# A change to a kernel

A Trainium2 kernel in raw Bass. Each change is traced through the code before it is run; then its result is given, and at the end why.

## The inputs

From the reference program:

~~~python
kernel_name = 'mk_conv_seq_d2_conv_nchw64_r2_2a6a9c'
~~~

The reference program's inputs, by name, type and shape:

~~~text
x: float32 [8, 32, 128, 128]
L0_conv_conv_w: float32 [72, 32]
L0_conv_bn_gamma: float32 [72]
L0_conv_bn_beta: float32 [72]
L0_conv_bn_mean: float32 [72]
L0_conv_bn_var: float32 [72]
L0_conv_lamb_l: float32 [32]
L0_conv_lamb_h: float32 [32]
L0_conv_inside_all: float32 [32, 1, 1]
L1_conv_w1: float32 [32, 32, 20, 20]
~~~

## The kernel

This version passes the check below. Parts that the changes do not touch are left out, as marked.

~~~python
from contextlib import ExitStack
import numpy as np
import concourse.bass as bass
from concourse import mybir
N, C, H = 8, 32, 128
MODES = 20
GROUPS, TAPS = 8, 9
J, Q, S = 4, 3, 2
PHI = 6
B10 = 10
SLOTS = 16
KINDS = 32
FRQ = S * PHI
PLANE = FRQ * B10
NINT, NCOL, NROW = 2 * PLANE, 2 * FRQ * 8, S * 2 * 4 * B10
NCOEF = NINT + NCOL + NROW
NT = TAPS + 2
NTG = GROUPS * TAPS
NLOG = NTG + 2
TERMS = 6
BLURRED = 5
NCOLS = N + N - BLURRED
GRP = PHI * B10
HALF = 33
NW = 2 * HALF
NF = MODES + 1
TRIPLES = 12
BPAD = 32
REACH = 4
O_TW = 0
O_LH = O_TW + 2 * NW
O_TURN = O_LH + 3 * H
O_BT = O_TURN + S * Q * C
NINV = O_BT + N * N
O_ONE = 0
# ... lines 36 to 38 left out
O_SEL = O_M3 + C
NTAP = O_SEL + 128
P_L, P_H, P_IN = 0, C, 2 * C
P_GAMMA = 3 * C
P_BETA, P_MEAN, P_VAR = P_GAMMA + 1, P_GAMMA + 2, P_GAMMA + 3
NPAR = P_GAMMA + 4
# ... lines 45 to 47 left out
def column(s, b):
    return b if s == 0 else (MODES - b) % MODES
# ... lines 50 to 55 left out
def blur_matrix(n):
    k = gaussian()
    m = np.zeros((n, n))
    for o in range(n):
        for i in range(2 * REACH + 1):
            m[o, min(max(o + i - REACH, 0), n - 1)] += k[i]
    return m
# ... lines 63 to 70 left out
        for at in (0, 14):
# ... lines 72 to 96 left out
    for cl in range(4):
# ... lines 98 to 176 left out
def hartley_conv_kernel(nc, x, lt_in, t2_in, coef_in, basis_in, inv_in, tap_in, params, conv_wt, mix_w, out):
    fp32 = mybir.dt.float32
    ALU = mybir.AluOpType
    ACT = mybir.ActivationFunctionType
    AX = mybir.AxisListType
    HC = C // 2
    def view(ap, *dims):
        return bass.AP(tensor=ap.tensor, offset=ap.offset, ap=[ap.ap[0], *[list(d) for d in dims]])
    ctx = ExitStack()
    with ctx:
        def sb(name, shape):
            return ctx.enter_context(nc.sbuf_tensor(name, shape, fp32))
        def sem(name):
            return ctx.enter_context(nc.semaphore(name))
        RING = 3
# ... lines 192 to 198 left out
        par = sb("par", [NLOG, NPAR])
        conv_sb = sb("conv_sb", [C, NTG])
        w_sb = sb("w_sb", [128, S * GRP, C])
# ... lines 202 to 215 left out
        xht = sb("xht", [128, 2, PLANE])
        spread = sb("spread", [128, N, PLANE])
        acc = sb("acc", [128, N, PLANE])
        eo = sb("eo", [128, GRP, 3, N])
        eo_raw = sb("eo_raw", [128, N - BLURRED, GRP, 3])
        idle = sb("idle", [128, 256])
        mixin = sb("mixin", [128, GRP, 3, 4, NCOLS])
        mixed = sb("mixed", [Q * C, 2, S, 2, NCOLS, BPAD])
        modes = sb("modes", [128, 2, (HC + 2) * NF + 1])
        cols = sb("cols", [128, 2, TRIPLES, NW])
        rows = sb("rows", [128, 2, C // 2, 2, H])
        ps = ctx.enter_context(nc.psum_tensor("ps", [128, 8, 512], fp32))
        lt_here, t2_here, taps_here, coef_here, inv_here = map(
            sem, ("lt_here", "t2_here", "taps_here", "coef_here", "inv_here"))
# ... lines 230 to 233 left out
        logit_done, tanh_done, taps_done, sel_done, kb_done, coef_done = map(
            sem, ("logit_done", "tanh_done", "taps_done", "sel_done", "kb_done", "coef_done"))
        row_coef_done, row_step, row_done, col_step, terms_done, xht_done = map(
            sem, ("row_coef_done", "row_step", "row_done", "col_step", "terms_done", "xht_done"))
        spread_done, acc_done, eo_done, raw_done, raw_step = map(
            sem, ("spread_done", "acc_done", "eo_done", "raw_done", "raw_step"))
        zeroed, placed_act, placed_dve, mix_done, mixed_act, mixed_dve, shares_done = map(
            sem, ("zeroed", "placed_act", "placed_dve", "mix_done", "mixed_act", "mixed_dve", "shares_done"))
        gaps_zero, turned, modes_act, modes_dve, t_done, cols_act, cols_dve = map(
            sem, ("gaps_zero", "turned", "modes_act", "modes_dve", "t_done", "cols_act", "cols_dve"))
        f_done, rows_act, rows_dve = map(sem, ("f_done", "rows_act", "rows_dve"))
        out_done = [sem(f"out_done{i}") for i in range(2)]
        B_S2, B_COEF = 4, 6
        LOGIT, SELECT, QFN = 16, 16, 256
        B_TURN, B_T, B_F, B_MIX = 1, 3, (5, 6, 7), 4
        def inv(offset, *dims):
            return view(k_inv[:, offset:offset + 1], *dims)
        block = ctx.enter_context(nc.Block())
        CHUNKS = [(s, r, 6 if s == 0 else 5) for s in range(3) for r in range(2)]
        PLACED = (1, 1, 2, 2, 3, 3)
        ROUND = 3
        SHARES = {n: sum(1 for m in range(BLURRED, N) if blur_matrix(N)[n, m]) for n in range(N)}
        def shares_until(n):
            return sum(SHARES[i] for i in range(n + 1))
        @block.sync
        def _(sp):
            by_pair = x.rearrange("n (k g) h w -> n k (g h w)", g=2).rearrange("n k (q e) -> n q k e", e=2 * H)
            def load(n, hs):
                u = n % RING
                if n >= RING:
                    sp.wait_ge(s1_done, (n - RING) * 2 + hs + 1)
                for m in range(2):
                    k = slice(8 * m + 4 * hs, 8 * m + 4 * hs + 4)
                    sp.dma_start(x_ring[:, u, k, :, :].rearrange("q k r w -> q k (r w)"),
                                 by_pair[n, :, k, :]).then_inc(x_here[u][hs], 16)
            sp.dma_start(k_lt[:, :], lt_in).then_inc(lt_here, 16)
            load(0, 0)
            load(0, 1)
            sp.dma_start(k_t2[:, :, :, :].rearrange("p a s k -> p (a s k)"), t2_in).then_inc(t2_here, 16)
            load(1, 0)
            sp.dma_start(par[:, :], params).then_inc(taps_here, 16)
            sp.dma_start(conv_sb[:, :], conv_wt).then_inc(taps_here, 16)
            sp.dma_start(k_tap[:, :], tap_in).then_inc(taps_here, 16)
            load(1, 1)
            for quad in range(4):
                sp.dma_start(k_coef[32 * quad:32 * quad + NT, :], coef_in[quad]).then_inc(coef_here, 16)
            sp.dma_start(k_basis[:, :, :].rearrange("p f m -> p (f m)"), basis_in).then_inc(coef_here, 16)
            load(2, 0)
            load(2, 1)
            sp.dma_start(k_inv[:, :], inv_in).then_inc(inv_here, 16)
            part = S * GRP // 2
            for n in range(3, N):
                for hs in range(2):
                    load(n, hs)
                if n in (4, 5):
                    cut = slice((n - 4) * part, (n - 3) * part)
                    sp.dma_start(w_sb[:, cut, :], mix_w[:, cut, :]).then_inc(weights_here[n - 4], 16)
            out_pair = out.rearrange("n (k g) h w -> n k (g h w)", g=2).rearrange("n k (q e) -> n q k e", e=2 * H)
            for n in range(N):
                u = n % 2
                for s in range(3):
                    sp.wait_ge(rows_act, n * ROUND + PLACED[2 * s])
                    sp.wait_ge(rows_dve, n * ROUND + PLACED[2 * s])
                    sp.dma_start(out_pair[n, :, s:HC:3, :],
                                 rows[:, u, s:HC:3, :, :].rearrange("q k r w -> q k (r w)")
                                 ).then_inc(out_done[u], 16)
            for u in range(2):
                sp.wait_ge(out_done[u], 48 * (N // 2))
        @block.tensor
        def _(pe):
            mm = nc.tensor.matmul
            def keep_busy(count):
                for _ in range(count):
                    mm(ps[:, 0, 0:256], idle[:, 0:128], idle[:, :], start=True, stop=True)
            def stage1(n, hs, r):
                u = n % RING
                if r == 0:
                    pe.wait_ge(x_here[u][hs], 32 * (n // RING) + 32)
                    if n >= 1:
                        pe.wait_ge(y_done, 2 * n - 1 + hs)
                for m in range(2):
                    for g in range(2):
                        k = 8 * m + 4 * hs
                        last = mm(ps[64 * m:64 * m + 64, 2 * hs + g, :], k_lt[64 * g:64 * g + 64, 64 * r:64 * r + 64],
                                  x_ring[64 * g:64 * g + 64, u, k:k + 4, r, :], start=(r == 0), stop=(r == 1))
                if r == 1:
                    last.then_inc(s1_done, 1)
# ... lines 321 to 338 left out
            def logits(n):
                if n == 0:
                    pe.wait_ge(taps_here, 48)
                pe.wait_ge(d_done, n + 1)
                mm(ps[0:NTG, B_S2, LOGIT:LOGIT + 1], conv_sb[:, :], data[0:C, n % 2, 2, 0:1],
                   start=True, stop=True).then_inc(logit_done, 1)
            def select(n):
                pe.wait_ge(taps_done, n + 1)
                mm(view(ps[:, B_S2 + 1, SELECT:SELECT + 1], (32, 2), (1, HC)), k_tap[:, O_SEL:], taps_by_c[:, :],
                   start=True, stop=True).then_inc(sel_done, 1)
            def coefficients(n):
                if n == 0:
                    pe.wait_ge(coef_here, 80)
                pe.wait_ge(kb_done, n + 1)
                if n >= 1:
                    pe.wait_ge(terms_done, n)
                    pe.wait_ge(row_coef_done, n)
                for cl in range(4):
                    mm(ps[32 * cl:32 * cl + 32, B_COEF, 0:NINT], kb[32 * cl:32 * cl + NT, :],
                       k_coef[32 * cl:32 * cl + NT, 0:NINT], start=True, stop=True)
                for cl in range(4):
                    r = 32 * (cl ^ 1)
                    last = mm(ps[32 * cl:32 * cl + 32, B_COEF + 1, 0:NCOL + NROW], kb[r:r + NT, :],
                              k_coef[r:r + NT, NINT:], start=True, stop=True)
                last.then_inc(coef_done, 1)
            pe.wait_ge(idle_ready, 1)
            keep_busy(4)
# ... lines 366 to 373 left out
                if n >= 1:
                    stage2(n - 1)
                stage1(n, 1, 0)
                stage1(n, 1, 1)
                if n >= 1:
                    logits(n - 1)
            keep_busy(2)
            select(N - 2)
            stage2(N - 1)
            coefficients(N - 2)
            logits(N - 1)
            keep_busy(4)
            select(N - 1)
            keep_busy(2)
            coefficients(N - 1)
            keep_busy(8)
            pe.wait_ge(inv_here, 16)
            pe.wait_ge(terms_done, N)
            keep_busy(4)
            for half in weights_here:
                pe.wait_ge(half, 16)
            pe.wait_ge(zeroed, 2)
            pe.wait_ge(placed_act, 4)
            pe.wait_ge(placed_dve, 3)
            for hi in range(2):
                for bh in range(2):
                    for b in range(5 * bh, 5 * bh + 5):
                        for q in range(Q):
                            at = (b % 5) * 8 * NCOLS
                            grp = (hi * Q + q) * B10 + b
                            for s in range(S):
                                last = mm(ps[q * C:(q + 1) * C, B_MIX + 2 * hi + bh, at:at + 8 * NCOLS],
                                          w_sb[:, s * GRP + grp, :], mixin[:, grp, 1 - s:3 - s, :, :],
                                          start=(s == 0), stop=(s == 1))
                    last.then_inc(mix_done, 1)
            def turn(n):
                if n >= 2:
                    pe.wait_ge(modes_act, n - 1)
                    pe.wait_ge(modes_dve, n - 1)
                if SHARES[n]:
                    pe.wait_ge(shares_done, shares_until(n))
                for s in range(S):
                    for j in range(J):
                        here = [q for q in range(Q) if (Q * j + q <= MODES // 2 if s == 0
                                                        else 0 < Q * j + q < MODES // 2)]
                        a = Q * j + here[0] if s == 0 else MODES - (Q * j + here[-1])
                        first = here[0] if s == 0 else Q - 1 - here[-1]
                        size = len(here) * HC
                        for quad in range(4):
                            slot = a + quad % 2
                            at = O_TURN + (s * Q + first) * C + quad // 2 * HC
                            last = mm(ps[32 * quad:32 * quad + 32, B_TURN + n % 2, slot * HC:slot * HC + size],
                                      mixed[:, j % 2, s, j // 2, n, :],
                                      view(k_inv[0:Q * C, at:at + 1], (C, len(here)), (1, HC)),
                                      start=True, stop=True)
                last.then_inc(turned, 1)
            def await_modes(n):
                pe.wait_ge(modes_act, n + 1)
                pe.wait_ge(modes_dve, n + 1)
                if n >= 1:
                    pe.wait_ge(cols_act, n)
                    pe.wait_ge(cols_dve, n)
            def to_columns(n, u):
                for t in range(TRIPLES // 2):
                    first = 3 * t * NF
                    for half in range(2):
                        part = slice(64 * half, 64 * half + 64)
                        for kind in range(2):
                            at = O_TW + kind * NW
                            last = mm(ps[64 * kind:64 * kind + 64, B_T + half, t * NW:(t + 1) * NW],
                                      modes[part, u, first:first + 64], k_inv[part, at:at + NW],
                                      start=True, stop=True)
                        if t == TRIPLES // 2 - 1:
                            last.then_inc(t_done, 1)
            def to_rows(n, u, part, next_columns=False):
                if part == 0:
                    pe.wait_ge(cols_act, n + 1)
                    pe.wait_ge(cols_dve, n + 1)
                for k in range(3 * part, 3 * part + 3):
                    s, r, nt = CHUNKS[k]
                    if k >= 3:
                        pe.wait_ge(rows_dve if k % 2 == 0 else rows_act, n * ROUND + PLACED[k - 3])
                    elif n >= 1:
                        pe.wait_ge(rows_dve if k % 2 == 0 else rows_act, (n - 1) * ROUND + PLACED[k + 3])
                    if k == 2 and next_columns:
                        await_modes(n + 1)
                    for g in range(2):
                        last = mm(ps[64 * g:64 * g + 64, B_F[k % 3], 0:nt * NW],
                                  inv(O_LH + s * H + r * H // 2, (1, H // 2)),
                                  cols[:, u, 6 * g:6 * g + nt, :], start=True, stop=True)
                    last.then_inc(f_done, 1)
            pe.wait_ge(gaps_zero, 1)
            pe.wait_ge(mixed_dve, 2)
            pe.wait_ge(mixed_act, 2)
            turn(0)
            keep_busy(2)
            await_modes(0)
            to_columns(0, 0)
            turn(1)
            for n in range(N):
                to_rows(n, n % 2, 0, next_columns=n + 1 < N)
                if n + 1 < N:
                    to_columns(n + 1, (n + 1) % 2)
                if n + 2 < N:
                    turn(n + 2)
                to_rows(n, n % 2, 1)
        def place_modes(copy, half, n):
            part = slice(64 * half, 64 * half + 64)
            return copy(view(modes[part, n % 2, 0:1], (NF, HC), (1, NF)),
                        view(ps[part, B_TURN + n % 2, 0:1], (1, HC), (HC, NF)))
        def place_rows(copy, k, u):
            s, r, nt = CHUNKS[k]
            return copy(view(rows[:, u, s, r, 0:1], (3 * 2 * H, nt), (H - HALF, 2), (1, HALF)),
                        view(ps[:, B_F[k % 3], 0:1], (NW, nt), (HALF, 2), (1, HALF)))
        def unmix(copy, hi, bh):
            for par in range(2):
                at = 5 * bh if par == 0 else MODES - 5 * bh
                step = 1 if par == 0 else -1
                last = copy(view(mixed[:, hi, par, 0, 0, at:at + 1], (BPAD, 2 * NCOLS), (step * B10, 2), (step, 5)),
                            view(ps[0:Q * C, B_MIX + 2 * hi + bh, 4 * NCOLS * par:4 * NCOLS * par + 1],
                                 (1, 2 * NCOLS), (2 * NCOLS, 2), (8 * NCOLS, 5)))
            return last
        def beside(cl):
            return cl % 2 * 2 + cl // 2
        def place_blurred(copy, cl):
            part = slice(C * cl, C * cl + C)
            return copy(view(mixin[part, 0, 0, beside(cl), 0:1], (4 * NCOLS, 3 * GRP), (1, N)),
                        view(eo[part, 0, 0, 0:1], (N, 3 * GRP), (1, N)))
        def place_raw(copy, i, cl):
            part = slice(C * cl, C * cl + C)
            return copy(view(mixin[part, 0, 0, beside(cl), N + i:N + i + 1], (4 * NCOLS, 3 * GRP)),
                        view(eo_raw[part, i, 0, 0:1], (1, 3 * GRP)))
        @block.scalar
        def _(act):
            def spread_taps(n):
                act.wait_ge(logit_done, n + 1)
                act.wait_ge(tanh_done, n + 1)
                nc.scalar.activation(tanh_sb[0:NTG, :], ps[0:NTG, B_S2, LOGIT:LOGIT + 1], ACT.Tanh,
                                     bias=bn[0:NTG, 1:2], scale=bn[0:NTG, 0:1]).then_inc(tanh_done, 1)
                act.wait_ge(tanh_done, n + 2)
                nc.scalar.mul(taps_by_c[:, :], spreads[:, :], tanh_sb[:, 0:1]).then_inc(taps_done, 1)
            def keep_kb(n):
                act.wait_ge(sel_done, n + 1)
                nc.scalar.copy(kb[:, :], view(ps[:, B_S2 + 1, SELECT:SELECT + 1], (32, 2), (1, HC))).then_inc(kb_done, 1)
            def keep_row_coef(n):
                act.wait_ge(coef_done, n + 1)
                if n >= 1:
                    act.wait_ge(row_step, 3 * n - 2)
                nc.scalar.copy(row_coef[:, :], ps[:, B_COEF + 1, NCOL:NCOL + NROW]).then_inc(row_coef_done, 1)
            act.wait_ge(setup, 1)
            nc.scalar.activation(bn[:, 3:4], bn[:, 2:3], ACT.Sqrt).then_inc(root_done, 1)
            nc.scalar.activation(bn[:, 7:8], bn[:, 2:3], ACT.Tanh)
            act.wait_ge(taps_here, 48)
            nc.scalar.copy(tanh_sb[:, :], k_tap[:, O_ONE:O_ONE + 1]).then_inc(tanh_done, 1)
            act.wait_ge(spreads_done, 2)
            for n in range(1, N + 1):
                if n >= 2:
                    keep_kb(n - 2)
                    keep_row_coef(n - 2)
                if n == N:
                    act.wait_ge(eo_done, 3)
                    act.wait_ge(zeroed, 2)
                    place_blurred(nc.scalar.copy, 0)
                spread_taps(n - 1)
            keep_kb(N - 1)
            place_blurred(nc.scalar.copy, 1)
            keep_row_coef(N - 1)
            place_blurred(nc.scalar.copy, 2).then_inc(placed_act, 1)
            for i, classes in enumerate((range(4), range(2), range(2))):
                act.wait_ge(raw_done, 3 * i + 3)
                for cl in classes:
                    last = place_raw(nc.scalar.copy, i, cl)
                last.then_inc(placed_act, 1)
            for i in range(2):
                act.wait_ge(mix_done, 2 * i + 1)
                unmix(nc.scalar.copy, i, 0).then_inc(mixed_act, 1)
            def modes_step(n, u):
                act.wait_ge(turned, n + 1)
                if n >= 2:
                    act.wait_ge(t_done, n * 2 - 2)
                place_modes(nc.scalar.copy, 0, n).then_inc(modes_act, 1)
            def cols_step(n, u):
                act.wait_ge(t_done, n * 2 + 1)
                nc.scalar.copy(cols[:, u, 0:6, :], ps[:, B_T, 0:6 * NW]).then_inc(cols_act, 1)
            def rows_step(n, chunks):
                if n >= 2 and chunks[0] < 3:
                    act.wait_ge(out_done[n % 2], n // 2 * 48)
                for k in chunks:
                    act.wait_ge(f_done, n * 6 + k + 1)
                    place_rows(nc.scalar.copy, k, n % 2).then_inc(rows_act, 1)
            modes_step(0, 0)
            cols_step(0, 0)
            modes_step(1, 1)
            for n in range(N):
                rows_step(n, (0, 2))
                if n + 1 < N:
                    cols_step(n + 1, (n + 1) % 2)
                if n + 2 < N:
                    modes_step(n + 2, n % 2)
                rows_step(n, (4,))
        @block.vector
        def _(dve):
            tt, tr, stt = nc.vector.tensor_tensor, nc.vector.tensor_reduce, nc.vector.scalar_tensor_tensor
            nc.vector.memset(idle[:, :], 0.5).then_inc(idle_ready, 1)
            def setup_taps():
                dve.wait_ge(taps_here, 48)
                nc.vector.tensor_scalar(bn[:, 2:3], par[:, P_VAR:P_VAR + 1], 1e-5, None, ALU.add).then_inc(setup, 1)
                nc.vector.tensor_scalar(gain[:, 0, :], par[:, P_IN:P_IN + C], 1.0, None, ALU.add)
                nc.vector.tensor_scalar(gain[:, 1, :], par[:, P_H:P_H + C], 1.0, None, ALU.add)
                tt(gain[:, 2, :], par[:, P_IN:P_IN + C], par[:, P_L:P_L + C], ALU.mult).then_inc(setup, 1)
                dve.wait_ge(setup, 2)
                tt(gain[:, 3, :], gain[:, 0, :], par[:, P_L:P_L + C], ALU.mult)
                tt(gain[:, 4, :], gain[:, 1, :], k_tap[:, O_M2:O_M3], ALU.mult)
                tt(gain[:, 5, :], gain[:, 2, :], k_tap[:, O_M3:O_SEL], ALU.mult).then_inc(setup, 1)
                dve.wait_ge(setup, 3)
                tt(gain[:, 6, :], gain[:, 3, :], k_tap[:, O_M1:O_M2], ALU.mult)
                tt(gain[:, 7, :], gain[:, 4, :], gain[:, 5, :], ALU.add).then_inc(setup, 1)
                dve.wait_ge(setup, 4)
                tt(spreads[:, :], gain[:, 6, :], gain[:, 7, :], ALU.add).then_inc(spreads_done, 1)
                dve.wait_ge(root_done, 1)
                nc.vector.reciprocal(bn[:, 4:5], bn[:, 3:4]).then_inc(setup, 1)
                dve.wait_ge(setup, 5)
                tt(bn[:, 5:6], bn[:, 4:5], par[:, P_GAMMA:P_GAMMA + 1], ALU.mult).then_inc(setup, 1)
# ... lines 597 to 601 left out
            def turn_rows(n, hs):
                dve.wait_ge(s1_done, 2 * n + hs + 1)
                if n >= 2:
                    dve.wait_ge(s2_done, n - 1)
                nc.vector.transpose(view(y_sb[:, n % 2, 0, 8 * hs, 0:1], (KINDS, 8), (KINDS * HC, 4), (1, 32)),
                                    view(ps[:, 2 * hs, 0:1], (1, 1024))).then_inc(y_done, 1)
            def turn_columns(n):
                dve.wait_ge(s2_done, n + 1)
                if n >= 2:
                    dve.wait_ge(row_step, 3 * (n - 2) + 1)
                nc.vector.transpose(data[:, n % 2, :, :].rearrange("p a k -> p (a k)"),
                                    view(ps[:, B_S2, 0:1], (1, SLOTS), (32, C))).then_inc(d_done, 1)
            def products(n):
                u = n % 2
                dve.wait_ge(coef_done, n + 1)
                coef = lambda bank, at, *dims: view(ps[:, B_COEF + bank, at:at + 1], *dims)
                here = lambda slot, kind, *dims: view(data[:, u, slot, kind:kind + 1], *dims)
                tt(view(terms[:, u, 0, 0:1], (1, 2), (TERMS * B10, FRQ), (TERMS, B10)),
                   here(2, 0, (B10, 2), (KINDS, FRQ), (1, B10)), coef(0, 0, (PLANE, 2), (B10, FRQ), (1, B10)), ALU.mult)
                dve.wait_ge(row_coef_done, n + 1)
                tt(view(col_prod[:, 0, 0:1], (8 * FRQ, 2), (8, FRQ), (1, 4)), here(2, 20, (0, 2), (KINDS, FRQ), (1, 4)),
                   coef(1, 0, (8 * FRQ, 2), (8, FRQ), (1, 4)), ALU.mult)
                tt(view(col_prod[:, 0, 4:5], (8, 2 * FRQ), (2, 2), (1, 2)), here(0, 20, (0, 2 * FRQ), (KINDS, 2), (2, 2)),
                   coef(1, 4, (8, 2 * FRQ), (2, 2), (1, 2)), ALU.mult).then_inc(col_step, 1)
                dve.wait_ge(col_step, 2 * n + 1)
                tr(coef(0, QFN, (1, 2 * FRQ)), col_prod[:, :, :], AX.X, ALU.add).then_inc(col_step, 1)
                dve.wait_ge(col_step, 2 * n + 2)
                tt(view(terms[:, u, 0, 2:3], (1, 2), (TERMS * B10, FRQ), (TERMS, B10)),
                   view(k_basis[:, 0, 0:1], (PLANE, 2), (B10, FRQ), (1, B10)),
                   coef(0, QFN, (FRQ, 2), (1, FRQ), (0, B10)), ALU.mult).then_inc(terms_done, 1)
            def total(n):
                dve.wait_ge(terms_done, n + 1)
                dve.wait_ge(row_done, n + 1)
                if n == 2:
                    dve.wait_ge(acc_done, 1)
                elif 2 < n < BLURRED + 2:
                    dve.wait_ge(spread_done, n - 2)
                elif n >= BLURRED + 2:
                    dve.wait_ge(raw_done, 3 * (n - BLURRED - 1))
                tr(xht[:, n % 2, :], terms[:, n % 2, :, :], AX.X, ALU.add).then_inc(xht_done, 1)
            def raw_planes(n):
                i, u = n - BLURRED, n % 2
                dve.wait_ge(xht_done, n + 1)
                plus, minus = xht[:, u, 0:GRP], xht[:, u, GRP:]
                tt(eo_raw[:, i, :, 0], plus, minus, ALU.subtract).then_inc(raw_done, 1)
                tt(eo_raw[:, i, :, 1], plus, minus, ALU.add).then_inc(raw_done, 1)
                tt(eo_raw[:, i, :, 2], minus, plus, ALU.subtract).then_inc(raw_done, 1)
            def place(i):
                dve.wait_ge(raw_done, 3 * i + 3)
                for cl in (2, 3):
                    last = place_raw(nc.vector.tensor_copy, i, cl)
                last.then_inc(placed_dve, 1)
            turn_rows(0, 0)
            turn_rows(0, 1)
            setup_taps()
            for n in range(1, N):
                turn_rows(n, 0)
                if n >= 2:
                    products(n - 2)
                turn_columns(n - 1)
                if 2 <= n < N - 1:
                    total(n - 2)
                turn_rows(n, 1)
            total(N - 3)
            turn_columns(N - 1)
            products(N - 2)
            total(N - 2)
            dve.wait_ge(eo_done, 3)
            dve.wait_ge(zeroed, 2)
            place_blurred(nc.vector.tensor_copy, 3).then_inc(placed_dve, 1)
            products(N - 1)
            place(1)
            total(N - 1)
            raw_planes(N - 1)
            place(2)
            for quad in range(4):
                slot = NF - 1 if quad % 2 == 0 else 0
                last = nc.vector.memset(view(ps[32 * quad:32 * quad + 32, B_TURN, slot * HC:slot * HC + 1],
                                             (512, 2), (1, HC)), 0.0)
            last.then_inc(gaps_zero, 1)
            for i in range(2):
                dve.wait_ge(mix_done, 2 * i + 2)
                unmix(nc.vector.tensor_copy, i, 1).then_inc(mixed_dve, 1)
            weight = blur_matrix(N)
            def shares(n):
                done = shares_until(n - 1)
                for m in range(BLURRED, N):
                    if weight[n, m]:
                        if done == 0:
                            dve.wait_ge(mixed_act, 2)
                            dve.wait_ge(mixed_dve, 2)
                        if done > shares_until(n - 1):
                            dve.wait_ge(shares_done, done)
                        there = view(mixed[:, 0, 0, 0, n, 0:1], (NCOLS * BPAD, 8), (1, BPAD))
                        more = view(mixed[:, 0, 0, 0, N + m - BLURRED, 0:1], (NCOLS * BPAD, 8), (1, BPAD))
                        stt(there, more, float(weight[n, m]), there,
                            op0=ALU.mult, op1=ALU.add).then_inc(shares_done, 1)
                        done += 1
            def modes_step(n, u):
                dve.wait_ge(turned, n + 1)
                if n >= 2:
                    dve.wait_ge(t_done, n * 2 - 2)
                place_modes(nc.vector.tensor_copy, 1, n).then_inc(modes_dve, 1)
            def cols_step(n, u):
                dve.wait_ge(t_done, n * 2 + 2)
                nc.vector.tensor_copy(cols[:, u, 6:TRIPLES, :],
                                      ps[:, B_T + 1, 0:(TRIPLES - 6) * NW]).then_inc(cols_dve, 1)
            def rows_step(n, chunks):
                if n >= 2 and chunks[0] < 3:
                    dve.wait_ge(out_done[n % 2], n // 2 * 48)
                for k in chunks:
                    dve.wait_ge(f_done, n * 6 + k + 1)
                    place_rows(nc.vector.tensor_copy, k, n % 2).then_inc(rows_dve, 1)
            shares(1)
            modes_step(0, 0)
            cols_step(0, 0)
            modes_step(1, 1)
            shares(2)
            for n in range(N):
                rows_step(n, (1,))
                if n + 1 < N:
                    cols_step(n + 1, (n + 1) % 2)
                if n + 2 < N:
                    modes_step(n + 2, n % 2)
                if n + 3 < N:
                    shares(n + 3)
                rows_step(n, (3, 5))
        @block.gpsimd
        def _(pool):
            tt = nc.gpsimd.tensor_tensor
            nc.gpsimd.memset(mixin[:, :, :, :, :], 0.0)
            nc.gpsimd.memset(mixed[:, :, :, :, :, :], 0.0)
            nc.gpsimd.memset(modes[:, :, :], 0.0).then_inc(zeroed, 1)
            def border_rows(n):
                u = n % 2
                pool.wait_ge(row_coef_done, n + 1)
                if n >= 2:
                    pool.wait_ge(xht_done, n - 1)
                for s in range(S):
                    at = 0 if s == 0 else 14
                    last = tt(view(row_prod[:, s, 0, 0, 0:1], (4 * B10, 2), (2 * B10, 2), (1, 2 * B10)),
                              view(data[:, u, at, 0:1], (0, 2), (KINDS, 2), (1, 2 * B10)),
                              view(row_coef[:, s * 8 * B10:s * 8 * B10 + 1], (4 * B10, 2), (2 * B10, 2), (1, 2 * B10)), ALU.mult)
                last.then_inc(row_step, 1)
                pool.wait_ge(row_step, 3 * n + 1)
                tt(view(row_half[:, 0, 0, 0, 0:1], (2 * B10, 4), (1, 2 * B10)),
                   view(row_prod[:, 0, 0, 0, 0:1], (4 * B10, 4), (1, 2 * B10)),
                   view(row_prod[:, 0, 0, 1, 0:1], (4 * B10, 4), (1, 2 * B10)), ALU.add).then_inc(row_step, 1)
                pool.wait_ge(row_step, 3 * n + 2)
                tt(view(row_fn[:, 0, 0, 0:1], (B10, 4), (1, B10)), view(row_half[:, 0, 0, 0, 0:1], (2 * B10, 4), (1, B10)),
                   view(row_half[:, 0, 0, 1, 0:1], (2 * B10, 4), (1, B10)), ALU.add).then_inc(row_step, 1)
                pool.wait_ge(row_step, 3 * n + 3)
                for s in range(S):
                    last = tt(view(terms[:, u, s * GRP, 4:5], (1, 2), (TERMS * B10, PHI), (TERMS, B10)),
                              view(k_basis[:, 2, s * GRP:s * GRP + 1], (PLANE, 2), (B10, PHI), (1, B10)),
                              view(row_fn[:, s, 0, 0:1], (B10, 2), (0, PHI), (1, B10)), ALU.mult)
                last.then_inc(row_done, 1)
            def blur(n):
                lo, hi = max(n - REACH, 0), min(n + REACH, N - 1) + 1
# ... lines 761 to 763 left out
                if n == 0:
                    pool.wait_ge(inv_here, 16)
                    tt(acc[:, lo:hi, :], src, weight, ALU.mult).then_inc(acc_done, 1)
                    return
                pool.wait_ge(acc_done, n)
                tt(spread[:, lo:hi, :], src, weight, ALU.mult).then_inc(spread_done, 1)
                pool.wait_ge(spread_done, n)
                tt(acc[:, lo:hi, :], acc[:, lo:hi, :], spread[:, lo:hi, :], ALU.add).then_inc(acc_done, 1)
            def planes():
                pool.wait_ge(acc_done, BLURRED)
                plus = view(acc[:, 0, 0:1], (PLANE, N), (1, GRP))
                minus = view(acc[:, 0, GRP:GRP + 1], (PLANE, N), (1, GRP))
                for plane, (a, b, op) in enumerate(((plus, minus, ALU.subtract), (plus, minus, ALU.add),
                                                    (minus, plus, ALU.subtract))):
                    tt(view(eo[:, 0, plane, 0:1], (1, N), (3 * N, GRP)), a, b, op).then_inc(eo_done, 1)
            def raw_planes(n):
                i, u = n - BLURRED, n % 2
                pool.wait_ge(xht_done, n + 1)
                plus, minus = xht[:, u, 0:GRP], xht[:, u, GRP:]
                tt(eo_raw[:, i, :, 0], plus, minus, ALU.subtract).then_inc(raw_done, 1)
                tt(eo_raw[:, i, :, 1], plus, minus, ALU.add).then_inc(raw_done, 1)
                tt(eo_raw[:, i, :, 2], minus, plus, ALU.subtract).then_inc(raw_done, 1)
            nc.gpsimd.memset(acc[:, REACH + 1:, :], 0.0)
            for n in range(N):
                border_rows(n)
                if n == 0:
                    nc.gpsimd.memset(rows[:, :, :, :, :], 0.0).then_inc(zeroed, 1)
                if n == BLURRED:
                    planes()
                if n < BLURRED:
                    blur(n)
                if BLURRED <= n < N - 1:
                    raw_planes(n)
def kernel(**inputs):
    import concourse.bacc as bacc
    from concourse.bass_utils import run_bass_kernel_spmd
    lt, t2, coef, basis = forward_tables()
    order = np.array([channel(p) for p in range(C)])
# ... lines 802 to 834 left out
    args = [nc.dram_tensor(k, a.shape, mybir.dt.from_np(a.dtype), kind="ExternalInput").ap()
            for k, a in arrays.items()]
    out = nc.dram_tensor("out", (N, C, H, H), mybir.dt.float32, kind="ExternalOutput").ap()
# ... lines 838 to 841 left out
~~~

## The check

Each version is built for the chip and then run in the instruction-level simulator with its race detector on. The run must end, and the outputs must be finite and agree with the reference within bounds. A version can fail by a data race, a semaphore race, a deadlock, NaN or inf, wrong values, a read of memory that it has not written, or a refusal by the build. The simulator fills memory that was never written with NaN and refuses most reads of bytes that still belong to an earlier tile.

## Change 1, to the kernel above

~~~diff
--- before.py
+++ after.py
@@ -19,7 +19,8 @@
 NLOG = NTG + 2
 TERMS = 6
 BLURRED = 5
-NCOLS = N + N - BLURRED
+FIRST = N + 1
+LATE = N - BLURRED - 1
 GRP = PHI * B10
 HALF = 33
 NW = 2 * HALF
@@ -219,8 +220,10 @@
         eo = sb("eo", [128, GRP, 3, N])
         eo_raw = sb("eo_raw", [128, N - BLURRED, GRP, 3])
         idle = sb("idle", [128, 256])
-        mixin = sb("mixin", [128, GRP, 3, 4, NCOLS])
-        mixed = sb("mixed", [Q * C, 2, S, 2, NCOLS, BPAD])
+        mixin = sb("mixin", [128, GRP, 3, 4, FIRST])
+        mixin_late = sb("mixin_late", [128, GRP, 3, 4, LATE])
+        mixed = sb("mixed", [Q * C, 2, S, 2, FIRST, BPAD])
+        mixed_late = sb("mixed_late", [Q * C, 2, S, 2, LATE, BPAD])
         modes = sb("modes", [128, 2, (HC + 2) * NF + 1])
         cols = sb("cols", [128, 2, TRIPLES, NW])
         rows = sb("rows", [128, 2, C // 2, 2, H])
@@ -237,15 +240,17 @@
             sem, ("row_coef_done", "row_step", "row_done", "col_step", "terms_done", "xht_done"))
         spread_done, acc_done, eo_done, raw_done, raw_step = map(
             sem, ("spread_done", "acc_done", "eo_done", "raw_done", "raw_step"))
-        zeroed, placed_act, placed_dve, mix_done, mixed_act, mixed_dve, shares_done = map(
-            sem, ("zeroed", "placed_act", "placed_dve", "mix_done", "mixed_act", "mixed_dve", "shares_done"))
+        zeroed, placed_act, placed_dve, late_act, late_dve = map(
+            sem, ("zeroed", "placed_act", "placed_dve", "late_act", "late_dve"))
+        mix_done, mixed_act, late_mix_done, late_mixed, shares_done = map(
+            sem, ("mix_done", "mixed_act", "late_mix_done", "late_mixed", "shares_done"))
         gaps_zero, turned, modes_act, modes_dve, t_done, cols_act, cols_dve = map(
             sem, ("gaps_zero", "turned", "modes_act", "modes_dve", "t_done", "cols_act", "cols_dve"))
         f_done, rows_act, rows_dve = map(sem, ("f_done", "rows_act", "rows_dve"))
         out_done = [sem(f"out_done{i}") for i in range(2)]
         B_S2, B_COEF = 4, 6
         LOGIT, SELECT, QFN = 16, 16, 256
-        B_TURN, B_T, B_F, B_MIX = 1, 3, (5, 6, 7), 4
+        B_TURN, B_T, B_F, B_MIX, B_LATE = 4, 1, (3, 6, 7), 0, 0
         def inv(offset, *dims):
             return view(k_inv[:, offset:offset + 1], *dims)
         block = ctx.enter_context(nc.Block())
@@ -377,35 +382,49 @@
                 stage1(n, 1, 1)
                 if n >= 1:
                     logits(n - 1)
+            def mix(part):
+                hi, bh = part // 2, part % 2
+                for b in range(5 * bh, 5 * bh + 5):
+                    for q in range(Q):
+                        at = b % 5 * 8 * FIRST
+                        grp = (hi * Q + q) * B10 + b
+                        for s in range(S):
+                            last = mm(ps[q * C:(q + 1) * C, B_MIX + part, at:at + 8 * FIRST],
+                                      w_sb[:, s * GRP + grp, :], mixin[:, grp, 1 - s:3 - s, :, :],
+                                      start=(s == 0), stop=(s == 1))
+                last.then_inc(mix_done, 1)
+            def mix_late(part):
+                if part == 0:
+                    pe.wait_ge(late_act, 2)
+                    pe.wait_ge(late_dve, 1)
+                hi, bh = part // 2, part % 2
+                for b in range(5 * bh, 5 * bh + 5):
+                    for q in range(Q):
+                        at = (hi * B10 + b) * 8 * LATE
+                        grp = (hi * Q + q) * B10 + b
+                        for s in range(S):
+                            last = mm(ps[q * C:(q + 1) * C, B_LATE, at:at + 8 * LATE],
+                                      w_sb[:, s * GRP + grp, :], mixin_late[:, grp, 1 - s:3 - s, :, :],
+                                      start=(s == 0), stop=(s == 1))
+                last.then_inc(late_mix_done, 1)
             keep_busy(2)
             select(N - 2)
             stage2(N - 1)
             coefficients(N - 2)
             logits(N - 1)
-            keep_busy(4)
-            select(N - 1)
-            keep_busy(2)
-            coefficients(N - 1)
-            keep_busy(8)
+            keep_busy(6)
             pe.wait_ge(inv_here, 16)
-            pe.wait_ge(terms_done, N)
-            keep_busy(4)
             for half in weights_here:
                 pe.wait_ge(half, 16)
             pe.wait_ge(zeroed, 2)
-            pe.wait_ge(placed_act, 4)
-            pe.wait_ge(placed_dve, 3)
-            for hi in range(2):
-                for bh in range(2):
-                    for b in range(5 * bh, 5 * bh + 5):
-                        for q in range(Q):
-                            at = (b % 5) * 8 * NCOLS
-                            grp = (hi * Q + q) * B10 + b
-                            for s in range(S):
-                                last = mm(ps[q * C:(q + 1) * C, B_MIX + 2 * hi + bh, at:at + 8 * NCOLS],
-                                          w_sb[:, s * GRP + grp, :], mixin[:, grp, 1 - s:3 - s, :, :],
-                                          start=(s == 0), stop=(s == 1))
-                    last.then_inc(mix_done, 1)
+            pe.wait_ge(placed_act, 1)
+            pe.wait_ge(placed_dve, 1)
+            mix(0)
+            select(N - 1)
+            mix(1)
+            coefficients(N - 1)
+            mix(2)
+            mix(3)
             def turn(n):
                 if n >= 2:
                     pe.wait_ge(modes_act, n - 1)
@@ -463,14 +482,27 @@
                                   cols[:, u, 6 * g:6 * g + nt, :], start=True, stop=True)
                     last.then_inc(f_done, 1)
             pe.wait_ge(gaps_zero, 1)
-            pe.wait_ge(mixed_dve, 2)
-            pe.wait_ge(mixed_act, 2)
+            pe.wait_ge(mixed_act, 4)
             turn(0)
-            keep_busy(2)
+            mix_late(0)
             await_modes(0)
             to_columns(0, 0)
             turn(1)
-            for n in range(N):
+            pe.wait_ge(terms_done, N)
+            pe.wait_ge(row_coef_done, N)
+            to_rows(0, 0, 0, next_columns=True)
+            mix_late(1)
+            to_columns(1, 1)
+            to_rows(0, 0, 1)
+            mix_late(2)
+            mix_late(3)
+            to_rows(1, 1, 0)
+            turn(2)
+            to_rows(1, 1, 1)
+            await_modes(2)
+            to_columns(2, 0)
+            turn(3)
+            for n in range(2, N):
                 to_rows(n, n % 2, 0, next_columns=n + 1 < N)
                 if n + 1 < N:
                     to_columns(n + 1, (n + 1) % 2)
@@ -489,20 +521,31 @@
             for par in range(2):
                 at = 5 * bh if par == 0 else MODES - 5 * bh
                 step = 1 if par == 0 else -1
-                last = copy(view(mixed[:, hi, par, 0, 0, at:at + 1], (BPAD, 2 * NCOLS), (step * B10, 2), (step, 5)),
-                            view(ps[0:Q * C, B_MIX + 2 * hi + bh, 4 * NCOLS * par:4 * NCOLS * par + 1],
-                                 (1, 2 * NCOLS), (2 * NCOLS, 2), (8 * NCOLS, 5)))
+                last = copy(view(mixed[:, hi, par, 0, 0, at:at + 1], (BPAD, 2 * FIRST), (step * B10, 2), (step, 5)),
+                            view(ps[0:Q * C, B_MIX + 2 * hi + bh, 4 * FIRST * par:4 * FIRST * par + 1],
+                                 (1, 2 * FIRST), (2 * FIRST, 2), (8 * FIRST, 5)))
+            return last
+        def unmix_late(copy, hi):
+            for par in range(2):
+                at = 0 if par == 0 else MODES
+                step = 1 if par == 0 else -1
+                src = hi * B10 * 8 * LATE + 4 * LATE * par
+                last = copy(view(mixed_late[:, hi, par, 0, 0, at:at + 1], (BPAD, 2 * LATE), (step * B10, 2), (step, B10)),
+                            view(ps[0:Q * C, B_LATE, src:src + 1], (1, 2 * LATE), (2 * LATE, 2), (8 * LATE, B10)))
             return last
         def beside(cl):
             return cl % 2 * 2 + cl // 2
         def place_blurred(copy, cl):
             part = slice(C * cl, C * cl + C)
-            return copy(view(mixin[part, 0, 0, beside(cl), 0:1], (4 * NCOLS, 3 * GRP), (1, N)),
+            return copy(view(mixin[part, 0, 0, beside(cl), 0:1], (4 * FIRST, 3 * GRP), (1, N)),
                         view(eo[part, 0, 0, 0:1], (N, 3 * GRP), (1, N)))
         def place_raw(copy, i, cl):
             part = slice(C * cl, C * cl + C)
-            return copy(view(mixin[part, 0, 0, beside(cl), N + i:N + i + 1], (4 * NCOLS, 3 * GRP)),
-                        view(eo_raw[part, i, 0, 0:1], (1, 3 * GRP)))
+            if i == 0:
+                to = view(mixin[part, 0, 0, beside(cl), N:N + 1], (4 * FIRST, 3 * GRP))
+            else:
+                to = view(mixin_late[part, 0, 0, beside(cl), i - 1:i], (4 * LATE, 3 * GRP))
+            return copy(to, view(eo_raw[part, i, 0, 0:1], (1, 3 * GRP)))
         @block.scalar
         def _(act):
             def spread_taps(n):
@@ -526,27 +569,32 @@
             act.wait_ge(taps_here, 48)
             nc.scalar.copy(tanh_sb[:, :], k_tap[:, O_ONE:O_ONE + 1]).then_inc(tanh_done, 1)
             act.wait_ge(spreads_done, 2)
-            for n in range(1, N + 1):
+            for n in range(1, N):
                 if n >= 2:
                     keep_kb(n - 2)
                     keep_row_coef(n - 2)
-                if n == N:
-                    act.wait_ge(eo_done, 3)
-                    act.wait_ge(zeroed, 2)
-                    place_blurred(nc.scalar.copy, 0)
                 spread_taps(n - 1)
+            keep_kb(N - 2)
+            act.wait_ge(eo_done, 3)
+            act.wait_ge(zeroed, 2)
+            place_blurred(nc.scalar.copy, 0)
+            keep_row_coef(N - 2)
+            place_blurred(nc.scalar.copy, 1)
+            def place(i):
+                act.wait_ge(raw_done, 3 * i + 3)
+                for cl in range(2):
+                    last = place_raw(nc.scalar.copy, i, cl)
+                return last
+            place(0).then_inc(placed_act, 1)
+            spread_taps(N - 1)
             keep_kb(N - 1)
-            place_blurred(nc.scalar.copy, 1)
-            keep_row_coef(N - 1)
-            place_blurred(nc.scalar.copy, 2).then_inc(placed_act, 1)
-            for i, classes in enumerate((range(4), range(2), range(2))):
-                act.wait_ge(raw_done, 3 * i + 3)
-                for cl in classes:
-                    last = place_raw(nc.scalar.copy, i, cl)
-                last.then_inc(placed_act, 1)
-            for i in range(2):
-                act.wait_ge(mix_done, 2 * i + 1)
-                unmix(nc.scalar.copy, i, 0).then_inc(mixed_act, 1)
+            for part in range(4):
+                if part == 2:
+                    keep_row_coef(N - 1)
+                    place(1).then_inc(late_act, 1)
+                act.wait_ge(mix_done, part + 1)
+                unmix(nc.scalar.copy, part // 2, part % 2).then_inc(mixed_act, 1)
+            place(2).then_inc(late_act, 1)
             def modes_step(n, u):
                 act.wait_ge(turned, n + 1)
                 if n >= 2:
@@ -561,10 +609,23 @@
                 for k in chunks:
                     act.wait_ge(f_done, n * 6 + k + 1)
                     place_rows(nc.scalar.copy, k, n % 2).then_inc(rows_act, 1)
+            def unmix_late_step(hi):
+                act.wait_ge(late_mix_done, 4)
+                unmix_late(nc.scalar.copy, hi).then_inc(late_mixed, 1)
             modes_step(0, 0)
             cols_step(0, 0)
             modes_step(1, 1)
-            for n in range(N):
+            rows_step(0, (0, 2))
+            cols_step(1, 1)
+            rows_step(0, (4,))
+            unmix_late_step(0)
+            unmix_late_step(1)
+            rows_step(1, (0, 2))
+            modes_step(2, 0)
+            rows_step(1, (4,))
+            cols_step(2, 0)
+            modes_step(3, 1)
+            for n in range(2, N):
                 rows_step(n, (0, 2))
                 if n + 1 < N:
                     cols_step(n + 1, (n + 1) % 2)
@@ -650,7 +711,7 @@
                 dve.wait_ge(raw_done, 3 * i + 3)
                 for cl in (2, 3):
                     last = place_raw(nc.vector.tensor_copy, i, cl)
-                last.then_inc(placed_dve, 1)
+                return last
             turn_rows(0, 0)
             turn_rows(0, 1)
             setup_taps()
@@ -662,38 +723,45 @@
                 if 2 <= n < N - 1:
                     total(n - 2)
                 turn_rows(n, 1)
+            plus = view(acc[:, 0, 0:1], (PLANE, N), (1, GRP))
+            minus = view(acc[:, 0, GRP:GRP + 1], (PLANE, N), (1, GRP))
+            dve.wait_ge(acc_done, BLURRED)
+            tt(view(eo[:, 0, 1, 0:1], (1, N), (3 * N, GRP)), plus, minus, ALU.add).then_inc(eo_done, 1)
+            tt(view(eo[:, 0, 2, 0:1], (1, N), (3 * N, GRP)), minus, plus, ALU.subtract).then_inc(eo_done, 1)
             total(N - 3)
             turn_columns(N - 1)
+            dve.wait_ge(eo_done, 3)
+            dve.wait_ge(zeroed, 2)
+            place_blurred(nc.vector.tensor_copy, 2)
+            place_blurred(nc.vector.tensor_copy, 3)
+            place(0).then_inc(placed_dve, 1)
             products(N - 2)
             total(N - 2)
-            dve.wait_ge(eo_done, 3)
-            dve.wait_ge(zeroed, 2)
-            place_blurred(nc.vector.tensor_copy, 3).then_inc(placed_dve, 1)
-            products(N - 1)
-            place(1)
-            total(N - 1)
-            raw_planes(N - 1)
-            place(2)
+            dve.wait_ge(kb_done, N)
             for quad in range(4):
                 slot = NF - 1 if quad % 2 == 0 else 0
                 last = nc.vector.memset(view(ps[32 * quad:32 * quad + 32, B_TURN, slot * HC:slot * HC + 1],
                                              (512, 2), (1, HC)), 0.0)
             last.then_inc(gaps_zero, 1)
-            for i in range(2):
-                dve.wait_ge(mix_done, 2 * i + 2)
-                unmix(nc.vector.tensor_copy, i, 1).then_inc(mixed_dve, 1)
+            products(N - 1)
+            place(1)
+            total(N - 1)
+            raw_planes(N - 1)
+            place(2).then_inc(late_dve, 1)
             weight = blur_matrix(N)
-            def shares(n):
-                done = shares_until(n - 1)
-                for m in range(BLURRED, N):
+            def shares(n, images):
+                done = shares_until(n - 1) + sum(1 for m in range(BLURRED, images[0]) if weight[n, m])
+                for m in images:
                     if weight[n, m]:
-                        if done == 0:
-                            dve.wait_ge(mixed_act, 2)
-                            dve.wait_ge(mixed_dve, 2)
+                        if m == BLURRED:
+                            dve.wait_ge(mixed_act, 4)
+                            more = view(mixed[:, 0, 0, 0, N, 0:1], (FIRST * BPAD, 8), (1, BPAD))
+                        else:
+                            dve.wait_ge(late_mixed, 2)
+                            more = view(mixed_late[:, 0, 0, 0, m - BLURRED - 1, 0:1], (LATE * BPAD, 8), (1, BPAD))
                         if done > shares_until(n - 1):
                             dve.wait_ge(shares_done, done)
-                        there = view(mixed[:, 0, 0, 0, n, 0:1], (NCOLS * BPAD, 8), (1, BPAD))
-                        more = view(mixed[:, 0, 0, 0, N + m - BLURRED, 0:1], (NCOLS * BPAD, 8), (1, BPAD))
+                        there = view(mixed[:, 0, 0, 0, n, 0:1], (FIRST * BPAD, 8), (1, BPAD))
                         stt(there, more, float(weight[n, m]), there,
                             op0=ALU.mult, op1=ALU.add).then_inc(shares_done, 1)
                         done += 1
@@ -712,25 +780,39 @@
                 for k in chunks:
                     dve.wait_ge(f_done, n * 6 + k + 1)
                     place_rows(nc.vector.tensor_copy, k, n % 2).then_inc(rows_dve, 1)
-            shares(1)
+            raws = tuple(range(BLURRED, N))
+            shares(1, raws)
             modes_step(0, 0)
             cols_step(0, 0)
             modes_step(1, 1)
-            shares(2)
-            for n in range(N):
+            shares(2, raws[:1])
+            rows_step(0, (1,))
+            cols_step(1, 1)
+            rows_step(0, (3, 5))
+            shares(2, raws[1:])
+            rows_step(1, (1,))
+            modes_step(2, 0)
+            shares(3, raws)
+            rows_step(1, (3, 5))
+            cols_step(2, 0)
+            modes_step(3, 1)
+            shares(4, raws)
+            for n in range(2, N):
                 rows_step(n, (1,))
                 if n + 1 < N:
                     cols_step(n + 1, (n + 1) % 2)
                 if n + 2 < N:
                     modes_step(n + 2, n % 2)
                 if n + 3 < N:
-                    shares(n + 3)
+                    shares(n + 3, raws)
                 rows_step(n, (3, 5))
         @block.gpsimd
         def _(pool):
             tt = nc.gpsimd.tensor_tensor
             nc.gpsimd.memset(mixin[:, :, :, :, :], 0.0)
+            nc.gpsimd.memset(mixin_late[:, :, :, :, :], 0.0)
             nc.gpsimd.memset(mixed[:, :, :, :, :, :], 0.0)
+            nc.gpsimd.memset(mixed_late[:, :, :, :, :, :], 0.0)
             nc.gpsimd.memset(modes[:, :, :], 0.0).then_inc(zeroed, 1)
             def border_rows(n):
                 u = n % 2
@@ -769,13 +851,10 @@
                 tt(spread[:, lo:hi, :], src, weight, ALU.mult).then_inc(spread_done, 1)
                 pool.wait_ge(spread_done, n)
                 tt(acc[:, lo:hi, :], acc[:, lo:hi, :], spread[:, lo:hi, :], ALU.add).then_inc(acc_done, 1)
-            def planes():
+            def first_plane():
                 pool.wait_ge(acc_done, BLURRED)
-                plus = view(acc[:, 0, 0:1], (PLANE, N), (1, GRP))
-                minus = view(acc[:, 0, GRP:GRP + 1], (PLANE, N), (1, GRP))
-                for plane, (a, b, op) in enumerate(((plus, minus, ALU.subtract), (plus, minus, ALU.add),
-                                                    (minus, plus, ALU.subtract))):
-                    tt(view(eo[:, 0, plane, 0:1], (1, N), (3 * N, GRP)), a, b, op).then_inc(eo_done, 1)
+                tt(view(eo[:, 0, 0, 0:1], (1, N), (3 * N, GRP)), view(acc[:, 0, 0:1], (PLANE, N), (1, GRP)),
+                   view(acc[:, 0, GRP:GRP + 1], (PLANE, N), (1, GRP)), ALU.subtract).then_inc(eo_done, 1)
             def raw_planes(n):
                 i, u = n - BLURRED, n % 2
                 pool.wait_ge(xht_done, n + 1)
@@ -788,10 +867,10 @@
                 border_rows(n)
                 if n == 0:
                     nc.gpsimd.memset(rows[:, :, :, :, :], 0.0).then_inc(zeroed, 1)
-                if n == BLURRED:
-                    planes()
                 if n < BLURRED:
                     blur(n)
+                if n == BLURRED - 1:
+                    first_plane()
                 if BLURRED <= n < N - 1:
                     raw_planes(n)
 def kernel(**inputs):
~~~

### Trace

1. Hunks in order.
- `NCOLS` (11) becomes `FIRST` = 9 and `LATE` = 2.
- `mixin` and `mixed` shrink to 9 columns; `mixin_late` and `mixed_late` are new.
- New semaphores `late_act`, `late_dve`, `late_mix_done`, `late_mixed`; `mixed_dve` goes.
- Banks: `B_TURN` 4/5, `B_T` 1/2, `B_F` (3,6,7), `B_MIX` 0..3, `B_LATE` 0.
- PE: `mix(part)`, `mix_late(part)`; the mix is interleaved with `select(7)` and `coefficients(7)`; the tail is reordered.
- `unmix_late` is new; `place_blurred` and `place_raw` get new strides.
- ACT: all four `unmix` calls, the late placing, a reordered tail.
- DVE: `eo` planes 1 and 2, more placing, the gap memset moved up, `shares` split.
- Pool: two memsets; `first_plane` increments `eo_done`.

2. Shapes. A mix part fills 5·72 = 360 columns of 512. The late mix reaches (10+9)·16+16 = 320 columns. `unmix_late` with par=1 writes offsets 20−10a−b, from 20 down to 1, inside `BPAD` 32. It reads up to 160+8+3+4+144 = 319. Columns 9+2 = 11 leave SBUF use unchanged. All fit.

3. `eo_done`. Pool increments once after `blur(4)`, DVE twice after `acc_done` ≥ 5. The value 3 needs all three, and both waiters ask for 3. Are the `eo` reads ordered? Yes, through `wait_ge(eo_done, 3)`. Can DVE block on `acc_done` 5? `blur(4)` needs image 4's `xht`, and `total(4)` runs at n=6 in the loop, ahead of this wait. No cycle there. `blur` is partly left out.

4. `mix(0)` writes bank 0; parts 1 to 3 write banks 1 to 3. The last reader is `turn_rows(7, 1)`. PE waits `placed_dve` ≥ 1, which DVE raises on `place(0)`, later in its queue than `turn_rows(7, 1)`. In the old code the mix used other banks, so this path is new. The Trainium skill, "PSUM — Partial Sum Buffer", gives the VectorE queue as strict FIFO and engine-attached increments as firing on completion. The increment therefore follows the transpose's reads. The same single increment covers `place_blurred(2)`, `(3)` and `place(0)`. `keep_busy(6)` writes bank 0 after `stage2(7)`, as `keep_busy(4)` did.

5. Deadlock up to the mix. ACT: `keep_kb(6)`, `eo_done`, `keep_row_coef(6)`, `place(0)` needing `raw_done` 3. Pool's `raw_planes(5)` needs `total(5)`, which needs `row_done` 6 and `terms_done` 6, both from earlier steps. `coefficients(6)` waits `terms_done` 6 and `row_coef_done` 6, both available. `logits(7)` needs `turn_columns(7)` on DVE, reached. `select(7)` needs `spread_taps(7)`, right after `place(0)`. `coefficients(7)` needs `kb_done` 8, `terms_done` 7 (`products(6)`) and `row_coef_done` 7. ACT then runs unmix 0 and 1, `keep_row_coef(7)`, and `place(1)` on `raw_done` 6. Pool's `raw_planes(6)` follows `total(6)`, which waits `row_done` 7 only. Every wait resolves.

6. `raw_done` passes from Pool (to 6) to DVE's `raw_planes(7)`. `total(7)` waits `raw_done` ≥ 3·(7−5−1) = 3, but DVE's `place(1)` waits 6 before it. The counts stay unambiguous.

7. The gap memset on banks 4 and 5, slots 20 and 0 (columns 320..335 or 0..15). Is bank 4/5 still in use? DVE waits `kb_done` 8, after ACT's read of bank 5; `spread_taps(7)`'s read of bank 4 precedes it on ACT. `turn_columns(7)` raised `d_done` 8, which PE waits for in `logits(7)`, ahead of `select(7)`, so `kb_done` 8 covers its read too. `stage2(7)`, `logits(7)` and `select(7)` are all behind those semaphores. Does anything overwrite the gaps later? `turn` writes slots 0..19 for even quads and 1..20 for odd quads, and nothing else writes banks 4/5 afterwards. The zeros survive.

8. `turn(0)` waits `gaps_zero` and `mixed_act` 4; `SHARES[0]` = 0, since 0+4 < 5. `mix_late(0)` writes bank 0 after `mixed_act` 4, so unmix of part 0 is complete. It waits `late_act` 2 (ACT `place(2)`, on `raw_done` 9) and `late_dve` 1. DVE reaches these without PE beyond `coefficients(7)`. `to_columns(0)` writes banks 1 and 2, also behind `mixed_act` 4; bank 3 likewise.

9. Accumulation in bank 0. Each group is `start` at s=0 and stop at s=1, back to back. The skill page above says a first matmul clears bits, not data, over the bank and its quadrants. Finished groups keep their data, and no two groups are open together. Interleaved work uses other banks, and no `keep_busy` follows `mix(0)`. The sums hold.

10. Banks 6 and 7 as `B_F`. The last coefficient readers are `products(7)` and `keep_row_coef(7)`. PE waits `terms_done` 8 and `row_coef_done` 8 before `to_rows(0, 0, 0)`. Ordered by those two lines.

11. `shares` counts: SHARES = 0,1,2,3,3,3,3,3. `shares(1)`: done=0, only m=5 has weight, count 1. `shares(2, (5,))`: done=1, no self-wait, count 2. `shares(2, (6,7))`: done = 1+1 = 2, waits `late_mixed` 2 and `shares_done` 2, count 3; m=7 has zero weight. `turn(2)` waits 3, `turn(3)` waits 6. These match. `turn(1)` reads column 1 while DVE writes column 2 of `mixed`: different bytes.

12. Tail cycle test. DVE `shares(2, raws[1:])` needs ACT `unmix_late`, which needs `late_mix_done` 4. PE reaches `mix_late(3)` after `to_rows(0,0,1)`: k=3 waits `rows_act` 1, k=4 `rows_dve` 1, k=5 `rows_act` 2, all earlier in their queues. `await_modes(1)` at k=2 needs `modes_step(1)` and `cols` 1, available. `to_rows(1,1,0)`: k=0 `rows_dve` 2, k=1 `rows_act` 3, k=2 `rows_dve` 3, all ahead of the late steps. `turn(2)` needs only `shares_done` 3 and `modes` 1. `to_rows(1,1,1)`: k=3 `rows_act` 4; k=4 `rows_dve` 4, after shares; k=5 `rows_act` 5. `await_modes(2)` needs `modes_step(2)` on both, placed before `rows_step(1,(4,))` on ACT and before `rows_step(1,(3,5))` on DVE, and after `turned` 3. No cycle.

13. Reuse in the tail. `to_columns(1)` overwrites banks 1/2 after `cols` ≥ 1; `to_columns(2)` after `cols` ≥ 2. `cols_step(2, 0)` overwrites `cols[:,0]` after `t_done` 5 or 6, raised by matmuls later than `to_rows(0)`; the Trainium skill, "TensorE: Matmul & The Clock Gate", says matmuls end in program order. `modes_step(2)` waits `t_done` 2, `modes_step(3)` waits 4. `turn(3)` waits `modes` 2 before bank 5. The loop from n=2 continues the old pattern: `cols_step(3)`, `modes_step(4)`, `shares(5)`, through n=7.

14. New SBUF tensors. `mixin_late` and `mixed_late` are zeroed by Pool ahead of the `zeroed` increment; ACT and DVE wait `zeroed` 2 before writing. `unmix_late` reads bank 0 on ACT alone after `late_mix_done` 4, with no later writer. Engine pairs per bank: ACT on partitions 0..63 and DVE on 64..127 for `place_modes`; `products(7)` and `keep_row_coef(7)` on bank 7 are split by `row_coef_done`. DVE's new `tt` inputs both start at partition 0.

15. No fault was found on the printed lines. The riskiest new accesses are the gap memset into banks 4/5, closed by `dve.wait_ge(kb_done, N)`, and `mix` into the stage-1 banks, closed by `pe.wait_ge(placed_dve, 1)`. A race on one of these reused banks is the remaining possibility; the version is expected to pass.

Verdict before the run: it passes the check (chance of passing: 72 in 100).

### Result

The version passed the check. It also gave the right result on a Trainium2 chip.

## Why change 1 passed

A near version failed with a data race:

~~~text
PsumBankConflict: PSUM bank conflict (core 0): Activation READ(ps) and the earlier PE WRITE(ps) both use PSUM bank 0, partitions 0-31, and nothing orders them: the earlier instruction is PE instruction #782 and engine Activation is only synchronized with PE instructions through #772.
Prior Instruction I-1083 :  PE Matmult out=[dt.float32@ps_set+160:[[4096, 32], [1, 16]]] in=[dt.float32@mixin_late_set+720:[[1440, 128], [1, 16]], dt.float32@w_sb_set+2880:[[3840, 128], [1, 32]]] start_tensor_calc=False stop_tensor_calc=True tile_size=(128, 32) tile_position=(0, 0) 
[cut]
~~~

From that version to this one:

~~~diff
--- before.py
+++ after.py
@@ -611,5 +611,5 @@
                     place_rows(nc.scalar.copy, k, n % 2).then_inc(rows_act, 1)
             def unmix_late_step(hi):
-                act.wait_ge(late_mix_done, 2 * hi + 2)
+                act.wait_ge(late_mix_done, 4)
                 unmix_late(nc.scalar.copy, hi).then_inc(late_mixed, 1)
             modes_step(0, 0)
@@ -618,6 +618,6 @@
             rows_step(0, (0, 2))
             cols_step(1, 1)
+            rows_step(0, (4,))
             unmix_late_step(0)
-            rows_step(0, (4,))
             unmix_late_step(1)
             rows_step(1, (0, 2))
~~~

`mix_late` packs all four parts into one bank, `B_LATE` = 0: parts 0 and 1 fill columns 0..159, parts 2 and 3 columns 160..319. The Trainium skill, "PSUM — Partial Sum Buffer", gives the rule: two engines may not be on one bank and 32-partition quadrant together, even at disjoint columns. The message states the same rule.

The line that keeps it is `act.wait_ge(late_mix_done, 4)`. Both `unmix_late` halves read after the increment on `mix_late(3)`'s last matmul, and no matmul writes bank 0 later.

The near version waited `2 * hi + 2`, so half 0 went ahead at 2, after `mix_late(1)`. That covers its columns but not the bank. I-1083 writes `ps_set+160`, which is (1·10+0)·16. It reads `mixin_late_set+720` (grp 30 × 24) and `w_sb_set+2880` ((60+30) × 32), so it is the s=1 matmul of `mix_late(2)` at b=0, q=0, partitions 0-31. The Activation read is not named; it is likely the first copy of `unmix_late_step(0)`, columns within 0..159. The skill page reports an error status and wrong read data for such overlaps; no chip run of the near version is shown.

The trace in hindsight. Step 14 decided it: `unmix_late` reads bank 0 "after `late_mix_done` 4, with no later writer". Step 15 ranked the gap memset and `mix` as riskiest; the near version broke at this wait.

Step 5 is false in "`total(6)`, which waits `row_done` 7 only": it also waits `terms_done` 7 and `spread_done` 4. Step 8's "without PE beyond `coefficients(7)`" does not hold for `late_act` 2: ACT runs `place(2)` after the fourth `unmix`, which waits `mix_done` 4 from `mix(3)`; that is ahead of `mix_late(0)` on PE, so the wait still resolves.

Step 4's `keep_busy(6)` ordering rested on the left-out `stage2` and on the old code; step 7's placing of `stage2(7)` rested on it too. Step 11's SHARES rested on the left-out `gaussian`. The pass with the race detector on settles, for the simulator, step 15's doubt about reused banks.

To carry over. When several matmul parts are packed into disjoint columns of one PSUM bank, check that the evacuating engine's wait covers every matmul that can still be writing that bank and quadrant, and not just the parts whose columns it reads.
